# A change to a kernel

A Trainium2 kernel in raw Bass. Each change is traced through the code before it is run; then its result is given, and at the end why.

## The inputs

From the reference program:

~~~python
kernel_name = 'mk_seq_postln_d1_jaxref_r4_c8ba6e'
~~~

The reference program's inputs, by name, type and shape:

~~~text
L0_attn_x: float32 [4, 1024, 512]
L0_attn_Wk: float32 [512, 512]
L0_attn_bk: float32 [512]
L0_attn_Wv: float32 [512, 512]
L0_attn_bv: float32 [512]
L0_attn_Wr: float32 [512, 512]
L0_attn_br: float32 [512]
L0_attn_Wo: float32 [512, 512]
L0_attn_bo: float32 [512]
L0_attn_tmk: float32 [1, 1, 512]
L0_attn_tmv: float32 [1, 1, 512]
L0_attn_tmr: float32 [1, 1, 512]
L0_attn_time_decay: float32 [512]
L0_attn_time_first: float32 [512]
L0_ffn_wg: float32 [512, 8]
L0_ffn_W: float32 [8, 512, 512]
L0_ffn_b: float32 [8, 512]
~~~

## The kernel

This version passes the check below. Parts that the changes do not touch are left out, as marked.

~~~python
from contextlib import ExitStack
import concourse.bass as bass
from concourse import mybir
ALU = mybir.AluOpType
ACT = mybir.ActivationFunctionType
AX_X = mybir.AxisListType.X
F32 = mybir.dt.float32
F32R = mybir.dt.float32r
I32 = mybir.dt.int32
U32 = mybir.dt.uint32
P = 128
BATCH, TIME, H = 4, 1024, 512
EXPERTS = 8
CH = H // P
TB = 512
HALVES = TIME // TB
BLOCKS = BATCH * HALVES
PAIRS = CH // 2
CHUNKS = BLOCKS * CH
TPB = TB // P
TOKENS = BATCH * TIME
TILES = TOKENS // P
SORTED = TILES + EXPERTS - 1
LISTS = SORTED + SORTED % 2
RING = 6
PART = 8
ID_RING = 2 * RING
AHEAD = 5
EPS = 1e-5
EXPONENT_CAP = 27.0
SIGMOID_CAP = 2.0 ** 80
LN_SHIFT = 60
LN2 = 0.6931471805599453
# ... lines 34 to 42 stand in the diff
        eng.wait_ge(sem, value)
class Block:
    def __init__(self, i, batch, half, prev=True, prev2=True, last=False):
        self.i, self.batch, self.half = i, batch, half
        self.prev, self.prev2, self.last = prev, prev2, last
# ... lines 48 to 55 left out
def build(nc, x, xT, w_square, w_experts, vectors, bo, b_experts, wg, out):
    x1_rows = nc.dram_tensor("x1_rows", [TOKENS + 1, H], F32, kind="Internal").ap()
    with ExitStack() as ctx:
        cursor = [0]
        def place(name, shape, dtype, at=None):
            size = 4
            for n in shape[1:]:
                size *= n
            size = (size + 31) // 32 * 32
            offset = cursor[0] if at is None else at
            if at is None:
# ... lines 67 to 81 stand in the diff
        xb = place("xb", [P, CH, TB + 1], F32)
        temps_at = cursor[0]
        ee = place("ee", [P, 2, 2, TB], F32)
# ... lines 85 to 88 left out
        state = place("state", [P, 2, 3, TB + 1], F32)
        cursor[0] = max(cursor[0], temps_at + 4 * 11 * 1024)
        rows_at = cursor[0]
# ... lines 92 to 98 stand in the diff
        wgs = place("wgs", [P, CH, EXPERTS], F32)
        wdec = place("wdec", [P, CH], F32)
        uw = place("uw", [P, CH], F32)
        nbr = place("nbr", [P, CH], F32)
        cap_u = place("cap_u", [P, CH], F32)
        start_state = place("start_state", [P, CH, 3], F32)
        carry = place("carry", [P, CH, 3], F32)
        bn = place("bn", [P, TPB, 6], F32)
        stats = place("stats", [P, TPB, 2], F32)
        rstd = place("rstd", [P, TPB], F32)
        nmr = place("nmr", [P, TPB], F32)
# ... lines 110 to 117 stand in the diff
        iota_q = place("iota_q", [P, P], F32)
# ... lines 119 to 125 left out
        assert cursor[0] <= nc.sbuf_usable_end, cursor[0]
# ... lines 127 to 154 stand in the diff
        work = place("work", [P, EXPERTS, TILES], F32)
# ... lines 156 to 164 left out
# ... lines 165 to 171 stand in the diff
        empty = place("empty", [P, SORTED], F32)
        ids = place("ids", [P, SORTED], U32)
        id_now = place("id_now", [P, ID_RING, 1], U32)
        bn2 = place("bn2", [P, RING, 6], F32)
# ... lines 176 to 183 stand in the diff
        rb = ctx.enter_context(nc.psum_tensor("rb", [P, TB], F32))
        y_ps = ctx.enter_context(nc.psum_tensor("y_ps", [P, 2, H], F32))
        t_ps = ctx.enter_context(nc.psum_tensor("t_ps", [P, CH, P], F32))
        lg_ps = ctx.enter_context(nc.psum_tensor("lg_ps", [P, TILES, EXPERTS], F32))
        y_banks = [y_ps[:, 0, :], y_ps[:, 1, :], kb[:], rb[:]]
        turn_banks = [vb[:], eb[:], t_ps[:].rearrange("p c q -> p (c q)"), kb[:]]
        vb_turned = vb[:].rearrange("p (c q) -> p c q", c=CH)
        list_ps = lg_ps[:].rearrange("p t e -> p (t e)")[:, 0:3 * LISTS]
        turned_ps = [t_ps[:], kb[:].rearrange("p (c q) -> p c q", c=CH)]
        def sem(name):
            return ctx.enter_context(nc.semaphore(name))
        waits_passed = sem("waits_passed")
# ... lines 196 to 202 stand in the diff
        x_loaded, x_padded, diffed, mixed_f32 = sem("x_loaded"), sem("x_padded"), sem("diffed"), sem("mixed_f32")
        mixed_hi, mixed_lo = sem("mixed_hi"), sem("mixed_lo")
        k_filled, v_filled, r_filled = sem("k_filled"), sem("v_filled"), sem("r_filled")
# ... lines 206 to 216 left out
        row_stored = [sem(f"row_stored{j}") for j in range(TPB)]
        y_filled, y_taken, bn_done, stats_done = sem("y_filled"), sem("y_taken"), sem("bn_done"), sem("stats_done")
        row_turned, x1T_moved = sem("row_turned"), sem("x1T_moved")
        var_ln, rstd_ready, nmr_ready, x1_ready = sem("var_ln"), sem("rstd_ready"), sem("nmr_ready"), sem("x1_ready")
        logits_done = sem("logits_done")
        route_const, routed, hot_ready, shifted = sem("route_const"), sem("routed"), sem("hot_ready"), sem("shifted")
# ... lines 223 to 232 stand in the diff
        scattered = [sem(f"scattered{n}") for n in range(RING)]
        def wait_apart(eng, sem, value):
            if not isinstance(value, int) or value > 0:
# ... lines 236 to 246 stand in the diff
        x1_v = x1_rows[0:TOKENS, :].rearrange("(n p) h -> n p h", p=P)
        w_v = w_square.rearrange("m (c p) o -> m p c o", p=P)
        we_v = w_experts.rearrange("e (c p) o -> e p c o", p=P)
        out_v = out.rearrange("b t h -> (b t) h")
        @block.sync
        def _(sp):
# ... lines 253 to 257 left out
            def load_rows(n, tiles, first=False):
                for j in tiles:
                    if not first:
                        wait_apart(sp, row_turned, n * TPB + (j + 1 - TPB))
                        wait_apart(sp, row_stored[j], n * 16)
                    sp.dma_start(rows[:, j], x_v[n * TPB + j]).then_inc(row_loaded[j], 16)
            def store_rows(n, tiles):
# ... lines 265 to 273 stand in the diff
                    wait_apart(sp, mixed_f32, i * 6 + 6)
# ... lines 275 to 288 stand in the diff
            for hp in range(2):
                half = slice(2 * hp, 2 * hp + 2)
                sp.dma_start(xb[:, half, 1:], xT_v[0, :, half, 0:TB]).then_inc(x_first[hp], 16)
# ... lines 292 to 299 stand in the diff
            sp.dma_start(wgs[:], wg.rearrange("(c p) e -> p c e", p=P)).then_inc(wg_loaded, 16)
            sp.wait_ge(consts_set, 1)
            sp.dma_start(x1_rows[TOKENS:TOKENS + 1, :], zero_row[:]).then_inc(zero_stored, 16)
# ... lines 303 to 323 stand in the diff
                g = i * CH + c
                if m == K:
                    bank, filled = kb[:], k_filled
                    wait(pe, d_ready, g)
                elif m == V:
                    bank, filled = vb[:], v_filled
                    wait(pe, evn_ready, g)
                else:
                    bank, filled = rb[:], r_filled
# ... lines 333 to 336 left out
                if first and m != K:
                    pe.wait_ge(w_lo, m + 2)
                o = c * P
                k = 0
                for h in range(CH):
                    if first and m == K and h % 2 == 0:
# ... lines 343 to 349 stand in the diff
            def bias_out(bank):
                pe.matmul(bank, ones[:], bo2[:], start=True, stop=False)
            def project_out(n, half, j):
                pe.wait_ge(wkv_done, n * 2 + 2)
# ... lines 354 to 360 stand in the diff
                    mm = pe.matmul(y_ps[:, j % 2, :], rw[:, half, c, j * P:(j + 1) * P], w_o[:, c, :],
                                   start=False, stop=(c == CH - 1))
                mm.then_inc(y_filled, 1)
            def turn_rows(n, j, bank=t_ps):
                pe.wait_ge(x1_ready, n * TPB + (j + 1))
                for c in range(CH):
                    mm = pe.transpose(bank[:, c, :], rows[:, j, c * P:(c + 1) * P], ident[:])
# ... lines 368 to 452 left out
            logits_before(3)
# ... lines 454 to 460 stand in the diff
                if j + 1 < TPB:
                    turn_last(j + 1)
                pe.wait_ge(x1T_moved, last * TPB + (j + 1))
                for c in range(CH):
                    mm = pe.matmul(lg_ps[:, last * TPB + j, :], x1T_last[:, j, c, :], wgs[:, c, :], start=(c == 0), stop=(c == CH - 1))
# ... lines 466 to 472 left out
            for t in range(TILES):
# ... lines 474 to 476 left out
                mm = pe.matmul(list_ps, place_q[:, t, :], place_list[:, t].rearrange("p w k -> p (w k)"),
                               start=(t == 0), stop=(t == TILES - 1))
# ... lines 479 to 505 stand in the diff
                for n in range(RING):
# ... lines 507 to 512 left out
        @block.scalar
# ... lines 514 to 520 stand in the diff
                act.wait_ge(r_filled, g + 1)
                act.activation(rb[:], rb[:], ACT.Exp, bias=nbr[:, c:c + 1], scale=-1.0).then_inc(er_ready, 1)
# ... lines 523 to 576 left out
            def norm(n, h):
                act.wait_ge(nmr_ready, n * 2 + (h + 1))
                for j in range(2 * h, 2 * h + 2):
                    act.activation(rows[:, j], rows[:, j], ACT.Identity, bias=nmr[:, j:j + 1],
                                   scale=rstd[:, j:j + 1]).then_inc(x1_ready, 1)
# ... lines 582 to 591 stand in the diff
            def step(s):
                i, m, m2 = s.i, s.i - 1, s.i - 2
                after = (1 - s.half, s.batch + s.half)
# ... lines 595 to 623 left out
                if not s.last:
                    mix_hi(i + 1, K, 1)
# ... lines 626 to 634 stand in the diff
                    enter_q(0, *after)
# ... lines 636 to 641 left out
# ... lines 642 to 649 stand in the diff
                if not s.last:
                    if s.half == 0:
# ... lines 652 to 665 left out
# ... lines 666 to 685 stand in the diff
# ... lines 686 to 691 left out
            last = BLOCKS - 1
            move_turned(last - 1, 0)
# ... lines 694 to 712 stand in the diff
                act.activation(x1T_last[:, j], turn_banks[j].rearrange("p (c q) -> p c q", c=CH), ACT.Copy).then_inc(x1T_moved, 1)
            norm_last(0)
# ... lines 715 to 732 stand in the diff
                act.wait_ge(var2_ln, k + 1)
                act.activation(rstd2[:, n:n + 1], rstd2[:, n:n + 1], ACT.Exp, scale=-0.5).then_inc(rstd2_ready, 1)
# ... lines 735 to 759 stand in the diff
# ... lines 760 to 762 left out
                pool.tensor_tensor(ee[:, p, b, :], ee[:, p, b, :], state[:, b, SB, 0:TB], ALU.add).then_inc(den_added, 1)
                pool.wait_ge(a_scanned, g + 1)
                pool.tensor_tensor(evn[:, p, b, :], evn[:, p, b, :], state[:, b, SA, 0:TB], ALU.add).then_inc(num_added, 1)
            def step(s):
# ... lines 767 to 771 left out
# ... lines 772 to 792 stand in the diff
            rc.append(pool.iota(iota_q[:], pattern=[[1, P]], base=0, channel_multiplier=0, allow_small_or_imprecise_dtypes=True))
            rc.append(pool.iota(steps[:], pattern=[[0, EXPERTS], [P, TILES]], base=0, channel_multiplier=0, allow_small_or_imprecise_dtypes=True))
            rc.append(pool.iota(iota_k[:], pattern=[[1, LISTS]], base=0, channel_multiplier=0, allow_small_or_imprecise_dtypes=True))
# ... lines 796 to 819 stand in the diff
                part_shape = [P, PART, 2, LISTS]
# ... lines 821 to 827 stand in the diff
                pool.indirect_dma_start(
                    out=xg[:, m % RING, :], out_offset=None, in_=x1_rows[:, :],
                    in_offset=bass.IndirectOffsetOnAxis(ap=id_now[:, m, :], axis=0)).then_inc(gathered[m % RING], 16)
# ... lines 831 to 855 left out
        def _(dve):
            def difference(n, batch=None):
# ... lines 858 to 862 left out
                dve.tensor_tensor(diff[:], xb[:, :, 1:], xb[:, :, 0:TB], ALU.subtract).then_inc(diffed, 1)
            def mix_matrix(n, m, hp):
                if not (isinstance(n, int) and n == 0 and m == K):
# ... lines 866 to 872 stand in the diff
            def running_max(i, c):
                g = i * CH + c
                dve.wait_ge(k_filled, g + 1)
# ... lines 876 to 934 left out
            def add_rows(n, j, bank=None):
                dve.wait_ge(row_loaded[j], n * 16 + 16)
                dve.wait_ge(y_filled, n * TPB + (j + 1))
                dve.tensor_tensor(rows[:, j], rows[:, j], y_ps[:, j % 2, :] if bank is None else bank, ALU.add).then_inc(y_taken, 1)
# ... lines 939 to 943 left out
            def statistics(n, j):
                dve.wait_ge(y_taken, n * TPB + (j + 3))
                dve.bn_stats(bn[:, j, :], rows[:, j]).then_inc(bn_done, 1)
# ... lines 947 to 1027 left out
            cs = [dve.memset(zero_row[:], 0.0), dve.memset(start_state[:], 0.0),
# ... lines 1029 to 1052 stand in the diff
            for hp in range(2):
                half = slice(2 * hp, 2 * hp + 2)
                dve.wait_ge(x_first[hp], 16)
                dve.tensor_tensor(diff[:, half], xb[:, half, 1:], xb[:, half, 0:TB], ALU.subtract).then_inc(diffed, 1)
                dve.wait_ge(diffed, hp + 1)
# ... lines 1058 to 1065 stand in the diff
            dve.tensor_tensor(b_split[:, LO], b_raw[:], b_split[:, HI].bitcast(F32), ALU.subtract).then_inc(b_lo, 1)
            mix_matrix(0, V, 0)
            mix_matrix(0, V, 1)
            first_lo(V, 0)
# ... lines 1070 to 1076 stand in the diff
            walk(dve, step, dve.Fori)
            last = BLOCKS - 1
# ... lines 1079 to 1082 left out
            def shift_last(j):
                dve.wait_ge(rstd_ready, last * 2 + (j + 1))
# ... lines 1085 to 1097 stand in the diff
                ins.then_inc(routed, 1)
# ... lines 1099 to 1136 left out
            dve.tensor_tensor(place_k[:], over(dest_f[:, 0, :, None], [P, TILES, LISTS]),
                              over(iota_k[:, None, :], [P, TILES, LISTS]), ALU.is_equal).then_inc(tile_placed, 1)
            dve.wait_ge(tile_placed, 1)
            dve.tensor_tensor(place_list[:, :, 0, :], place_k[:], over(token1[:, :, None], [P, TILES, LISTS]), ALU.mult)
            for t in range(0, TILES, PART):
# ... lines 1142 to 1172 stand in the diff
                dve.bn_aggr(stats2[:, n, :], bn2[:, n, :]).then_inc(stats2_done, 1)
            def shift2(k, n):
# ... lines 1175 to 1199 stand in the diff
    from concourse.bass_utils import run_bass_kernel_spmd
# ... lines 1201 to 1220 left out
~~~

## The check

Each version is built for the chip and then run in the instruction-level simulator with its race detector on. The run must end, and the outputs must be finite and agree with the reference within bounds. A version can fail by a data race, a semaphore race, a deadlock, NaN or inf, wrong values, a read of memory that it has not written, or a refusal by the build. The simulator fills memory that was never written with NaN and refuses most reads of bytes that still belong to an earlier tile.

## Change 1, to the kernel above

~~~diff
--- before.py
+++ after.py
@@ -34,9 +34,7 @@
 START = -1e30
 K, V, R, O = range(4)
 HI, LO = range(2)
-EXPERT_ORDER = (0, 3, 1, 4, 2, 5, 6, 7)
 SQ, SA, SB = range(3)
-BIAS_ROWS = 2 * EXPERTS
 VEC_BK, VEC_BV, VEC_BR, VEC_MK, VEC_MV, VEC_MR, VEC_DECAY, VEC_FIRST = range(8)
 def wait(eng, sem, value):
     if not isinstance(value, int) or value > 0:
@@ -67,15 +65,20 @@
                 cursor[0] += size
             return nc.alloc_sbuf_tensor_at(name, shape, dtype, offset=offset)
         base = nc.sbuf_base + (-nc.sbuf_base) % 32
-        cursor[0] = base
-        mat = 2 * CH * H * 4
-        w_kvr = place("w_kvr", [P, 3, 2, CH, H], F32R)
-        mixed = place("mixed", [P, 3, 2, CH, TB], F32R)
+        half_mat = CH * H * 4
+        mat = 2 * half_mat
+        part_at = {("w", K): base, ("x", K): base + mat, ("x", V): base + 2 * mat, ("w", V): base + 3 * mat,
+                   ("w", R): base + 4 * mat, ("x", R): base + 5 * mat}
+        w_kvr = [place(f"w_kvr{m}", [P, 2, CH, H], F32R, at=part_at["w", m]) for m in (K, V, R)]
+        mixed = [place(f"mixed{m}", [P, 2, CH, TB], F32R, at=part_at["x", m]) for m in (K, V, R)]
+        unsplit = [place(f"unsplit{m}", [P, 2, CH, TB], F32, at=part_at["x", m]) for m in (K, V, R)]
+        w_e = place("w_e", [P, EXPERTS, CH, H], F32, at=base)
+        assert EXPERTS * half_mat == 4 * mat
+        cursor[0] = base + 6 * mat
+        rw = place("rw", [P, HALVES, CH, TB], F32)
         w_o = place("w_o", [P, CH, H], F32)
-        rw = place("rw", [P, HALVES, CH, TB], F32)
-        cursor[0] = base + 8 * mat
-        w_e_bytes = EXPERTS * mat
-        unsplit = place("unsplit", [P, 3, 2, CH, TB], F32, at=base + 3 * mat)
+        pad_at = cursor[0]
+        cursor[0] += 4 * 4 * H
         diff_at = cursor[0]
         diff = place("diff", [P, CH, TB], F32)
         xb_at = cursor[0]
@@ -92,7 +95,6 @@
         rows = place("rows", [P, TPB, H], F32)
         x1T_at = cursor[0]
         x1T = place("x1T", [P, CH, P], F32)
-        bias_rows = place("bias_rows", [P, H], F32R)
         bo2 = place("bo2", [P, H], F32R)
         ident = place("ident", [P, P], F32)
         vec = place("vec", [P, 8, CH], F32)
@@ -110,8 +112,6 @@
         eps_t = place("eps_t", [P, 1], F32)
         cap_t = place("cap_t", [P, 1], F32)
         cap27 = place("cap27", [P, 1], F32)
-        part = place("part", [P, 1], F32)
-        part8 = place("part8", [P, 1], F32)
         behind = place("behind", [P, P], F32R)
         ones = place("ones", [P, P], F32R)
         one_t = place("one_t", [P, 1], F32)
@@ -127,28 +127,21 @@
         filled = place("filled", [P, P], F32, at=x1T_at)
         w_raw = [place(f"w_raw{m}", [P, CH, H], F32, at=at)
                  for m, at in enumerate((temps_at, temps_at + 4 * 4 * TB, temps_at + 4 * 8 * TB))]
-        raw_at = base + 7 * mat
-        b_raw = place("b_raw", [EXPERTS + 1, H], F32, at=raw_at)
-        b_split = place("b_split", [EXPERTS + 1, 2, H], F32R, at=raw_at + 4 * H)
-        zero_row = place("zero_row", [1, H], F32, at=raw_at + 4 * 3 * H)
-        w_e = place("w_e", [P, EXPERTS, 2, CH, H], F32R, at=base)
-        assert w_e_bytes == diff_at - base
-        we_raw = [place(f"we_raw{n}", [P, CH, H], F32, at=at) for n, at in enumerate((diff_at, xb_at))]
-        xgT = place("xgT", [P, 3, 2, CH, P], F32R, at=diff_at)
-        assert 4 * 3 * 2 * CH * P <= temps_at - diff_at
+        b_raw = place("b_raw", [1, H], F32, at=pad_at)
+        b_split = place("b_split", [1, 2, H], F32R, at=pad_at + 4 * H)
+        zero_row = place("zero_row", [1, H], F32, at=pad_at + 4 * 3 * H)
+        rows_last = place("rows_last", [P, TPB, H], F32, at=diff_at)
+        b_all = place("b_all", [P, EXPERTS, H], F32, at=part_at["w", R])
+        cursor[0] = part_at["x", R]
+        xg = place("xg", [P, RING, H], F32)
+        yo = place("yo", [P, RING, H], F32)
+        xgT = place("xgT", [P, 3, CH, P], F32)
+        assert cursor[0] <= part_at["x", R] + 2 * mat
         x1T_last = place("x1T_last", [P, TPB, CH, P], F32, at=temps_at)
         cursor[0] = temps_at
         place_q = place("place_q", [P, TILES, P], F32R)
         place_k = place("place_k", [P, TILES, LISTS], F32)
-        xg_at = cursor[0]
         place_list = place("place_list", [P, TILES, 3, LISTS], F32R)
-        arrays_at = cursor[0]
-        cursor[0] = temps_at
-        yo = place("yo", [P, RING, H], F32)
-        assert cursor[0] <= xg_at
-        xg = place("xg", [P, RING, H], F32, at=xg_at)
-        assert xg_at + 4 * RING * H <= rows_at
-        cursor[0] = arrays_at
         lg = place("lg", [P, TILES, EXPERTS], F32)
         hot = place("hot", [P, EXPERTS, TILES], F32R)
         gate_e = place("gate_e", [P, TILES, EXPERTS], F32)
@@ -165,7 +158,7 @@
         starts = place("starts", [P, EXPERTS], F32)
         after = place("after", [P, SORTED, EXPERTS], F32)
         assert cursor[0] <= rows_at, (cursor[0], rows_at)
-        cursor[0] = rows_at
+        cursor[0] = xb_at
         tile_e = place("tile_e", [P, SORTED], F32)
         tile_ei = place("tile_ei", [P, SORTED], I32)
         gates = place("gates", [P, SORTED], F32)
@@ -176,8 +169,7 @@
         stats2 = place("stats2", [P, RING, 2], F32)
         rstd2 = place("rstd2", [P, RING], F32)
         nmr2 = place("nmr2", [P, RING], F32)
-        sel_e = place("sel_e", [P, 3, P], F32R)
-        assert cursor[0] <= rows_at + 4 * (TPB * H + CH * P), cursor[0] - rows_at
+        assert cursor[0] <= temps_at, cursor[0] - temps_at
         kb = ctx.enter_context(nc.psum_tensor("kb", [P, TB], F32))
         eb = ctx.enter_context(nc.psum_tensor("eb", [P, TB], F32))
         vb = ctx.enter_context(nc.psum_tensor("vb", [P, TB], F32))
@@ -196,7 +188,7 @@
         vec_loaded, w_loaded = sem("vec_loaded"), {n: sem(f"w_loaded{n}") for n in (V, R, O)}
         x_first, w_k_loaded = [sem(f"x_first{n}") for n in range(2)], [sem(f"w_k_loaded{n}") for n in range(2)]
         bias_zero = sem("bias_zero")
-        b_loaded, wg_loaded, bias_moved, zero_stored = sem("b_loaded"), sem("wg_loaded"), sem("bias_moved"), sem("zero_stored")
+        wg_loaded, bias_moved, zero_stored = sem("wg_loaded"), sem("bias_moved"), sem("zero_stored")
         consts_set, decay_exp, vec_ready = sem("consts_set"), sem("decay_exp"), sem("vec_ready")
         w_hi, w_lo, b_hi, b_lo = sem("w_hi"), sem("w_lo"), sem("b_hi"), sem("b_lo")
         ident_zero, ident_ready, bo_loaded = sem("ident_zero"), sem("ident_ready"), sem("bo_loaded")
@@ -223,10 +215,9 @@
         tile_placed, gate_split, gate_placed = sem("tile_placed"), sem("gate_split"), sem("gate_placed")
         gate_exp, counted, placed, listed = sem("gate_exp"), sem("counted"), sem("placed"), sem("listed")
         ids_ready, tiles_ready = sem("ids_ready"), sem("tiles_ready")
-        we_loaded = [sem(f"we_loaded{n}") for n in range(2)]
-        we_hi, we_lo = sem("we_hi"), [sem(f"we_lo{n}") for n in range(2)]
+        we_loaded, biases_loaded, last_loaded = sem("we_loaded"), sem("biases_loaded"), sem("last_loaded")
         id_set, gathered = sem("id_set"), [sem(f"gathered{n}") for n in range(RING)]
-        turned, turned_hi, turned_lo, sel_set = sem("turned"), sem("turned_hi"), sem("turned_lo"), sem("sel_set")
+        turned, turned_moved, bias_added = sem("turned"), sem("turned_moved"), sem("bias_added")
         expert_filled, bn2_done, stats2_done = sem("expert_filled"), sem("bn2_done"), sem("stats2_done")
         var2_ln, rstd2_ready, nmr2_ready, out_ready = (
             sem("var2_ln"), sem("rstd2_ready"), sem("nmr2_ready"), sem("out_ready"))
@@ -236,11 +227,6 @@
                 eng.wait_ge(sem, value)
                 if not isinstance(value, int):
                     eng.sem_inc(waits_passed, 1)
-        def expert_lo(eng, q):
-            e = EXPERT_ORDER[q]
-            eng.wait_ge(we_hi, q + 1)
-            eng.tensor_tensor(w_e[:, e, LO], we_raw[q % 2][:], w_e[:, e, HI].bitcast(F32),
-                              ALU.subtract).then_inc(we_lo[q % 2], 1)
         block = ctx.enter_context(nc.Block())
         xT_v = xT.rearrange("b (c p) t -> b p c t", p=P)
         x_v = x.rearrange("b (n p) h -> (b n) p h", p=P)
@@ -265,9 +251,9 @@
                 for j in tiles:
                     wait_apart(sp, x1_ready, n * TPB + (j + 1))
                     sp.dma_start(x1_v[n * TPB + j], rows[:, j]).then_inc(row_stored[j], 16)
-            def load_expert(q):
-                wait(sp, we_lo[q % 2], q // 2)
-                sp.dma_start(we_raw[q % 2][:], we_v[EXPERT_ORDER[q]]).then_inc(we_loaded[q % 2], 16)
+            def load_experts(experts):
+                for e in experts:
+                    sp.dma_start(w_e[:, e], we_v[e]).then_inc(we_loaded, 16)
             def step(s):
                 i, m = s.i, s.i - 1
                 if not s.last:
@@ -275,14 +261,17 @@
                     load_x(i + 1, s.batch + s.half, 1 - s.half)
                 else:
                     sp.wait_ge(mixed_f32, BLOCKS * 6)
-                    load_expert(0)
-                    load_expert(1)
+                    for j in range(TPB):
+                        sp.dma_start(rows_last[:, j], x_v[i * TPB + j]).then_inc(last_loaded, 16)
                 if not s.prev:
                     load_rows(0, range(TPB), first=True)
                 if s.prev2:
                     load_rows(m, (0, 1))
                     store_rows(i - 2, (2, 3))
                     load_rows(m, (2, 3))
+                if s.last:
+                    sp.wait_ge(k_filled, CHUNKS)
+                    load_experts(range(EXPERTS // 2))
                 if s.prev:
                     store_rows(m, (0, 1))
             sp.dma_start(vec[:], vectors).then_inc(vec_loaded, 16)
@@ -292,8 +281,7 @@
             for hp in range(2):
                 half = slice(2 * hp, 2 * hp + 2)
                 sp.dma_start(w_raw[K][:, half], w_v[K][:, half]).then_inc(w_k_loaded[hp], 16)
-            sp.dma_start(b_raw[0:EXPERTS, :], b_experts).then_inc(b_loaded, 16)
-            sp.dma_start(b_raw[EXPERTS:EXPERTS + 1, :], bo).then_inc(bo_loaded, 16)
+            sp.dma_start(b_raw[:], bo).then_inc(bo_loaded, 16)
             for n in (V, R):
                 sp.dma_start(w_raw[n][:], w_v[n]).then_inc(w_loaded[n], 16)
             sp.dma_start(w_o[:], w_v[O]).then_inc(w_loaded[O], 16)
@@ -303,21 +291,17 @@
             sp.wait_ge(b_lo, 1)
             sp.wait_ge(bias_zero, 1)
             for s in range(2):
-                sp.dma_start(bias_rows[s * EXPERTS:(s + 1) * EXPERTS, :].bitcast(F32),
-                             b_split[0:EXPERTS, s, :].bitcast(F32)).then_inc(bias_moved, 16)
-                sp.dma_start(bo2[s:s + 1, :].bitcast(F32),
-                             b_split[EXPERTS:EXPERTS + 1, s, :].bitcast(F32)).then_inc(bias_moved, 16)
+                sp.dma_start(bo2[s:s + 1, :].bitcast(F32), b_split[:, s, :].bitcast(F32)).then_inc(bias_moved, 16)
             walk(sp, step, sp.Fori)
-            load_expert(2)
-            load_rows(BLOCKS - 1, (0, 1))
-            load_expert(3)
+            sp.wait_ge(v_filled, CHUNKS)
+            load_experts(range(EXPERTS // 2, EXPERTS))
+            sp.wait_ge(r_filled, CHUNKS)
+            sp.dma_start(b_all[:].rearrange("p e o -> p (e o)"),
+                         b_experts.rearrange("e o -> (e o)").partition_broadcast(P)).then_inc(biases_loaded, 16)
             store_rows(BLOCKS - 2, (2, 3))
-            load_rows(BLOCKS - 1, (2, 3))
-            load_expert(4)
-            load_expert(5)
-            store_rows(BLOCKS - 1, range(TPB))
-            for q in range(6, EXPERTS):
-                load_expert(q)
+            for j in range(TPB):
+                sp.wait_ge(x1_ready, (BLOCKS - 1) * TPB + (j + 1))
+                sp.dma_start(x1_v[(BLOCKS - 1) * TPB + j], rows_last[:, j]).then_inc(row_stored[j], 16)
         @block.tensor
         def _(pe):
             def project(i, m, c):
@@ -343,7 +327,7 @@
                         pe.wait_ge(w_lo, h // 2 + 1)
                         pe.wait_ge(mixed_lo, h // 2 + 1)
                     for a, bb in ((HI, HI), (HI, LO), (LO, HI)):
-                        mm = pe.matmul(bank, w_kvr[:, m, a, h, o:o + P], mixed[:, m, bb, h, :],
+                        mm = pe.matmul(bank, w_kvr[m][:, a, h, o:o + P], mixed[m][:, bb, h, :],
                                        start=(k == 0), stop=(k == 3 * CH - 1))
                         k += 1
                 mm.then_inc(filled, 1)
@@ -354,7 +338,7 @@
                 pe.wait_ge(y_taken, n * TPB + (j + 1))
                 if isinstance(n, int) and n == 0 and j == 0:
                     pe.wait_ge(w_loaded[O], 16)
-                    pe.wait_ge(bias_moved, 64)
+                    pe.wait_ge(bias_moved, 32)
                     pe.wait_ge(route_const, 1)
                 bias_out(y_ps[:, j % 2, :])
                 for c in range(CH):
@@ -454,7 +438,7 @@
             def turn_last(j):
                 pe.wait_ge(x1_ready, last * TPB + (j + 1))
                 for c in range(CH):
-                    mm = pe.transpose(turn_banks[j][:, c * P:(c + 1) * P], rows[:, j, c * P:(c + 1) * P], ident[:])
+                    mm = pe.transpose(turn_banks[j][:, c * P:(c + 1) * P], rows_last[:, j, c * P:(c + 1) * P], ident[:])
                 mm.then_inc(row_turned, 1)
             turn_last(0)
             for j in range(TPB):
@@ -479,27 +463,23 @@
             mm.then_inc(listed, 1)
             def turn(k, r, n):
                 pe.wait_ge(gathered[n], r * 16 + 16)
-                wait(pe, turned_lo, k - 1)
+                wait(pe, turned_moved, k - 1)
                 for c in range(CH):
                     mm = pe.transpose(turned_ps[n % 2][:, c, :], xg[:, n, c * P:(c + 1) * P], ident[:])
                 mm.then_inc(turned, 1)
             def expert(k, n):
                 parity, third = n % 2, n % 3
                 e = pe.value_load(tile_ei[0:1, bass.ds(k, 1)], min_val=0, max_val=EXPERTS - 1)
-                pe.wait_ge(turned_lo, k + 1)
-                pe.wait_ge(sel_set, k + 1)
+                pe.wait_ge(turned_moved, k + 1)
                 pe.wait_ge(y_taken, k + (TILES + 1))
-                pe.matmul(y_ps[:, parity, :], sel_e[:, third, :], bias_rows[:], start=True, stop=False)
                 for c in range(CH):
-                    for a, bb in ((HI, HI), (HI, LO), (LO, HI)):
-                        mm = pe.matmul(y_ps[:, parity, :], xgT[:, third, a, c, :],
-                                       w_e[:, bass.ds(e, 1), bb, c, :].rearrange("p u o -> p (u o)"),
-                                       start=False, stop=(c == CH - 1 and (a, bb) == (LO, HI)))
+                    mm = pe.matmul(y_ps[:, parity, :], xgT[:, third, c, :],
+                                   w_e[:, bass.ds(e, 1), c, :].rearrange("p u o -> p (u o)"),
+                                   start=(c == 0), stop=(c == CH - 1))
                 mm.then_inc(expert_filled, 1)
             pe.wait_ge(tiles_ready, 1)
             pe.wait_ge(ids_ready, 1)
-            for n in range(2):
-                pe.wait_ge(we_lo[n], EXPERTS // 2)
+            pe.wait_ge(we_loaded, EXPERTS * 16)
             turn(0, 0, 0)
             turn(1, 0, 1)
             with pe.Fori(0, SORTED // RING) as r:
@@ -514,7 +494,7 @@
         def _(act):
             def mix_hi(n, m, hp):
                 act.wait_ge(mixed_f32, n * 6 + (2 * m + hp + 1))
-                act.activation(mixed[:, m, HI, 2 * hp:2 * hp + 2, :], unsplit[:, m, LO, 2 * hp:2 * hp + 2, :],
+                act.activation(mixed[m][:, HI, 2 * hp:2 * hp + 2, :], unsplit[m][:, LO, 2 * hp:2 * hp + 2, :],
                                ACT.Copy).then_inc(mixed_hi, 1)
             def gate_r(i, c):
                 g = i * CH + c
@@ -582,10 +562,6 @@
             def move_turned(n, j, bank=t_ps):
                 act.wait_ge(row_turned, n * TPB + (j + 1))
                 act.activation(x1T[:], bank[:], ACT.Copy).then_inc(x1T_moved, 1)
-            def expert_hi(q):
-                e = EXPERT_ORDER[q]
-                act.wait_ge(we_loaded[q % 2], q // 2 * 16 + 16)
-                act.activation(w_e[:, e, HI], we_raw[q % 2][:], ACT.Copy).then_inc(we_hi, 1)
             def weight(i, c):
                 weight_arg(i, c)
                 weight_now(i, c)
@@ -626,9 +602,6 @@
                 if s.prev2:
                     move_turned(m2, 2)
                 reciprocal_guess(i, 0)
-                if s.last:
-                    act.wait_ge(k_filled, CHUNKS)
-                    expert_hi(0)
                 if s.half == 0:
                     keep(i, 2)
                 if not s.last:
@@ -642,8 +615,6 @@
                 if not s.last:
                     mix_hi(i + 1, V, 0)
                     mix_hi(i + 1, V, 1)
-                else:
-                    expert_hi(1)
                 gate_r(i, 2)
                 if s.prev:
                     deviation(m, 0)
@@ -666,20 +637,19 @@
             act.activation(wdec[:], vec[:, VEC_DECAY, :], ACT.Exp).then_inc(decay_exp, 1)
             for hp in range(2):
                 act.wait_ge(w_k_loaded[hp], 16)
-                act.activation(w_kvr[:, K, HI, 2 * hp:2 * hp + 2], w_raw[K][:, 2 * hp:2 * hp + 2], ACT.Copy).then_inc(w_hi, 1)
+                act.activation(w_kvr[K][:, HI, 2 * hp:2 * hp + 2], w_raw[K][:, 2 * hp:2 * hp + 2], ACT.Copy).then_inc(w_hi, 1)
             mix_hi(0, K, 0)
             mix_hi(0, K, 1)
-            act.wait_ge(b_loaded, 16)
             act.wait_ge(bo_loaded, 16)
             act.activation(b_split[:, HI], b_raw[:], ACT.Copy).then_inc(b_hi, 1)
             act.wait_ge(w_loaded[V], 16)
-            act.activation(w_kvr[:, V, HI], w_raw[V][:], ACT.Copy).then_inc(w_hi, 1)
+            act.activation(w_kvr[V][:, HI], w_raw[V][:], ACT.Copy).then_inc(w_hi, 1)
             mix_hi(0, V, 0)
             mix_hi(0, V, 1)
             act.wait_ge(w_loaded[R], 16)
-            act.activation(w_kvr[:, R, HI], w_raw[R][:], ACT.Copy).then_inc(w_hi, 1)
+            act.activation(w_kvr[R][:, HI], w_raw[R][:], ACT.Copy).then_inc(w_hi, 1)
             act.wait_ge(consts_set, 1)
-            act.wait_ge(vec_ready, 6)
+            act.wait_ge(vec_ready, 4)
             enter_q(0, 0, 0)
             enter_q(1, 0, 0)
             enter_ab(0, 0, 0, 0)
@@ -694,19 +664,17 @@
             move_turned(last - 1, 1)
             reciprocal_guess(last, 1)
             deviation(last - 1, 1)
-            expert_hi(2)
             norm(last - 1, 1)
             move_turned(last - 1, 2)
             act.wait_ge(logits_done, last * TPB - 1)
             move_turned(last - 1, 3, vb_turned)
-            expert_hi(3)
             def norm_last(j):
                 act.wait_ge(stats_done, last * TPB + (j + 1))
                 act.activation(rstd[:, j:j + 1], stats[:, j, 1:2], ACT.Ln, bias=eps_t[:]).then_inc(var_ln, 1)
                 act.wait_ge(var_ln, last * 2 + (j + 1))
                 act.activation(rstd[:, j:j + 1], rstd[:, j:j + 1], ACT.Exp, scale=-0.5).then_inc(rstd_ready, 1)
                 act.wait_ge(nmr_ready, last * 2 + (j + 1))
-                act.activation(rows[:, j], rows[:, j], ACT.Identity, bias=nmr[:, j:j + 1],
+                act.activation(rows_last[:, j], rows_last[:, j], ACT.Identity, bias=nmr[:, j:j + 1],
                                scale=rstd[:, j:j + 1]).then_inc(x1_ready, 1)
             def move_last(j):
                 act.wait_ge(row_turned, last * TPB + (j + 1))
@@ -715,18 +683,13 @@
             for j in range(1, TPB):
                 norm_last(j)
                 move_last(j - 1)
-            expert_hi(4)
             move_last(TPB - 1)
             act.wait_ge(shifted, 1)
             act.activation(gate_e[:], lg[:], ACT.Exp).then_inc(gate_exp, 1)
-            expert_hi(5)
-            act.wait_ge(y_filled, TILES)
-            expert_hi(6)
-            expert_hi(7)
-            def turned_split_hi(k, n):
+            def move_gathered(k, n):
                 act.wait_ge(turned, k + 1)
                 wait(act, expert_filled, k - 2)
-                act.activation(xgT[:, n % 3, HI], turned_ps[n % 2], ACT.Copy).then_inc(turned_hi, 1)
+                act.activation(xgT[:, n % 3], turned_ps[n % 2], ACT.Copy).then_inc(turned_moved, 1)
             def norm2(k, n):
                 act.wait_ge(stats2_done, k + 1)
                 act.activation(rstd2[:, n:n + 1], stats2[:, n, 1:2], ACT.Ln, bias=eps_t[:]).then_inc(var2_ln, 1)
@@ -735,25 +698,23 @@
                 act.wait_ge(nmr2_ready, k + 1)
                 act.activation(yo[:, n], yo[:, n], ACT.Identity, bias=nmr2[:, n:n + 1],
                                scale=rstd2[:, n:n + 1]).then_inc(out_ready, 1)
-            for n in range(2):
-                act.wait_ge(we_lo[n], EXPERTS // 2)
             for k in range(3):
-                turned_split_hi(k, k)
+                move_gathered(k, k)
             rounds = (SORTED - 3) // RING
             with act.Fori(0, rounds) as r:
                 for n in range(RING):
-                    turned_split_hi(r * RING + (n + 3), (n + 3) % RING)
+                    move_gathered(r * RING + (n + 3), (n + 3) % RING)
                     norm2(r * RING + n, n)
             for k in range(rounds * RING, SORTED):
                 if k + 3 < SORTED:
-                    turned_split_hi(k + 3, (k + 3) % RING)
+                    move_gathered(k + 3, (k + 3) % RING)
                 norm2(k, k % RING)
         @block.gpsimd
         def _(pool):
             def mix_lo(n, m, hp):
                 pool.wait_ge(mixed_hi, n * 6 + (2 * m + hp + 1))
-                pool.tensor_tensor(mixed[:, m, LO, 2 * hp:2 * hp + 2, :], unsplit[:, m, LO, 2 * hp:2 * hp + 2, :],
-                                   mixed[:, m, HI, 2 * hp:2 * hp + 2, :].bitcast(F32),
+                pool.tensor_tensor(mixed[m][:, LO, 2 * hp:2 * hp + 2, :], unsplit[m][:, LO, 2 * hp:2 * hp + 2, :],
+                                   mixed[m][:, HI, 2 * hp:2 * hp + 2, :].bitcast(F32),
                                    ALU.subtract).then_inc(mixed_lo, 1)
             def leave(i, c):
                 g = i * CH + c
@@ -772,21 +733,15 @@
                 if not s.last:
                     mix_lo(i + 1, K, 0)
                     mix_lo(i + 1, K, 1)
-                else:
-                    expert_lo(pool, 0)
                 leave(i, 2)
                 if not s.last:
                     mix_lo(i + 1, V, 0)
                     mix_lo(i + 1, V, 1)
-                else:
-                    expert_lo(pool, 1)
                 leave(i, 3)
             pool.memset(ident[:], 0.0).then_inc(ident_zero, 1)
             pool.wait_ge(ident_zero, 1)
             pool.affine_select(out=ident[:], in_=ident[:], compare_op=ALU.not_equal, fill=1.0, base=0,
                                pattern=[[-1, P]], channel_multiplier=1).then_inc(ident_ready, 1)
-            pool.iota(part[:], pattern=[[0, 1]], base=0, channel_multiplier=1,
-                      allow_small_or_imprecise_dtypes=True).then_inc(ident_zero, 1)
             rc = []
             rc.append(pool.memset(filled[:], 0.0))
             rc.append(pool.memset(segment[:], 1.0))
@@ -796,24 +751,22 @@
             rc.append(pool.iota(token1[:], pattern=[[P, TILES]], base=1, channel_multiplier=1, allow_small_or_imprecise_dtypes=True))
             rc.append(pool.iota(rank8[:], pattern=[[-1, EXPERTS]], base=EXPERTS, channel_multiplier=0, allow_small_or_imprecise_dtypes=True))
             rc[-1].then_inc(ident_zero, 1)
-            pool.wait_ge(ident_zero, 3)
+            pool.wait_ge(ident_zero, 2)
             pool.memset(segment[:, :, 0:1], 0.0)
             pool.affine_select(out=behind[:], in_=filled[:], compare_op=ALU.is_gt, fill=-1.0, base=0,
                                pattern=[[1, P]], channel_multiplier=-1).then_inc(ident_zero, 1)
+            pool.wait_ge(ident_zero, 3)
+            pool.memset(filled[:], 1.0).then_inc(ident_zero, 1)
             pool.wait_ge(ident_zero, 4)
-            pool.memset(filled[:], 1.0).then_inc(ident_zero, 1)
-            pool.wait_ge(ident_zero, 5)
             pool.tensor_copy(ones[:], filled[:]).then_inc(route_const, 1)
             for hp in range(2):
                 pool.wait_ge(w_hi, hp + 1)
                 half = slice(2 * hp, 2 * hp + 2)
-                pool.tensor_tensor(w_kvr[:, K, LO, half], w_raw[K][:, half], w_kvr[:, K, HI, half].bitcast(F32), ALU.subtract).then_inc(w_lo, 1)
+                pool.tensor_tensor(w_kvr[K][:, LO, half], w_raw[K][:, half], w_kvr[K][:, HI, half].bitcast(F32), ALU.subtract).then_inc(w_lo, 1)
             for m in (V, R):
                 pool.wait_ge(w_hi, m + 2)
-                pool.tensor_tensor(w_kvr[:, m, LO], w_raw[m][:], w_kvr[:, m, HI].bitcast(F32), ALU.subtract).then_inc(w_lo, 1)
+                pool.tensor_tensor(w_kvr[m][:, LO], w_raw[m][:], w_kvr[m][:, HI].bitcast(F32), ALU.subtract).then_inc(w_lo, 1)
             walk(pool, step, pool.Fori)
-            for q in (2, 3, 5):
-                expert_lo(pool, q)
             pool.wait_ge(gate_split, 1)
             pool.wait_ge(tile_placed, 1)
             for t in range(0, TILES, PART):
@@ -821,7 +774,6 @@
                 pool.tensor_tensor(place_list[:, t:t + PART, 1:3, :], place_k[:, t:t + PART, None, :].to_broadcast(part_shape),
                                    gate_parts[:, :, t:t + PART].rearrange("p w t -> p t w").bitcast(F32)[:, :, :, None].to_broadcast(part_shape),
                                    ALU.mult).then_inc(gate_placed, 1)
-            expert_lo(pool, 6)
             def gather(k, m):
                 pool.tensor_copy(id_now[:, m, :], ids[:, bass.ds(k, 1)]).then_inc(id_set, 1)
                 wait_apart(pool, id_set, k + 1)
@@ -866,7 +818,7 @@
                     dve.wait_ge(diffed, n + 2)
                 wait(dve, (k_filled, v_filled, r_filled)[m], n * CH)
                 for h in range(2 * hp, 2 * hp + 2):
-                    ins = dve.scalar_tensor_tensor(out=unsplit[:, m, LO, h, :], in0=diff[:, h, :],
+                    ins = dve.scalar_tensor_tensor(out=unsplit[m][:, LO, h, :], in0=diff[:, h, :],
                                                    scalar=vec[:, VEC_MK + m, h:h + 1], in1=xb[:, h, 0:TB],
                                                    op0=ALU.mult, op1=ALU.add)
                 ins.then_inc(mixed_f32, 1)
@@ -1029,24 +981,18 @@
                   dve.memset(eps_t[:], EPS), dve.memset(cap_t[:], -LN_SHIFT * LN2), dve.memset(cap27[:], EXPONENT_CAP),
                   dve.memset(one_t[:], 1.0)]
             cs[-1].then_inc(consts_set, 1)
-            dve.memset(bias_rows[:].bitcast(F32), 0.0)
             dve.memset(bo2[:].bitcast(F32), 0.0).then_inc(bias_zero, 1)
             dve.wait_ge(consts_set, 1)
-            dve.wait_ge(ident_zero, 2)
-            dve.tensor_scalar(part8[:], part[:], float(EXPERTS), float(EXPERTS), ALU.is_ge, ALU.mult).then_inc(vec_ready, 1)
-            dve.wait_ge(vec_ready, 1)
-            dve.tensor_tensor(part8[:], part[:], part8[:], ALU.subtract).then_inc(vec_ready, 1)
-            dve.wait_ge(vec_ready, 2)
             dve.wait_ge(vec_loaded, 16)
             dve.tensor_scalar(start_state[:, :, SQ], vec[:, VEC_BK, :], -1.0, START, ALU.mult, ALU.add)
             dve.tensor_scalar(nbr[:], vec[:, VEC_BR, :], -1.0, None, ALU.mult).then_inc(vec_ready, 1)
             dve.wait_ge(decay_exp, 1)
             dve.tensor_scalar(wdec[:], wdec[:], -1.0, None, ALU.mult).then_inc(vec_ready, 1)
+            dve.wait_ge(vec_ready, 2)
+            dve.tensor_tensor(uw[:], vec[:, VEC_FIRST, :], wdec[:], ALU.add).then_inc(vec_ready, 1)
+            dve.wait_ge(vec_ready, 3)
+            dve.tensor_scalar(cap_u[:], uw[:], -1.0, EXPONENT_CAP, ALU.mult, ALU.add).then_inc(vec_ready, 1)
             dve.wait_ge(vec_ready, 4)
-            dve.tensor_tensor(uw[:], vec[:, VEC_FIRST, :], wdec[:], ALU.add).then_inc(vec_ready, 1)
-            dve.wait_ge(vec_ready, 5)
-            dve.tensor_scalar(cap_u[:], uw[:], -1.0, EXPONENT_CAP, ALU.mult, ALU.add).then_inc(vec_ready, 1)
-            dve.wait_ge(vec_ready, 6)
             dve.sem_inc(y_taken, 2)
             dve.memset(xb[:, :, 0:1], 0.0).then_inc(x_padded, 1)
             dve.wait_ge(x_padded, 1)
@@ -1058,8 +1004,8 @@
                 mix_matrix(0, K, hp)
             def first_lo(m, hp):
                 dve.wait_ge(mixed_hi, 2 * m + hp + 1)
-                dve.tensor_tensor(mixed[:, m, LO, 2 * hp:2 * hp + 2, :], unsplit[:, m, LO, 2 * hp:2 * hp + 2, :],
-                                  mixed[:, m, HI, 2 * hp:2 * hp + 2, :].bitcast(F32), ALU.subtract).then_inc(mixed_lo, 1)
+                dve.tensor_tensor(mixed[m][:, LO, 2 * hp:2 * hp + 2, :], unsplit[m][:, LO, 2 * hp:2 * hp + 2, :],
+                                  mixed[m][:, HI, 2 * hp:2 * hp + 2, :].bitcast(F32), ALU.subtract).then_inc(mixed_lo, 1)
             first_lo(K, 0)
             first_lo(K, 1)
             dve.wait_ge(b_hi, 1)
@@ -1070,7 +1016,7 @@
             first_lo(V, 1)
             mix_matrix(0, R, 0)
             mix_matrix(0, R, 1)
-            dve.wait_ge(bias_moved, 64)
+            dve.wait_ge(bias_moved, 32)
             dve.wait_ge(zero_stored, 16)
             running_max(0, 0)
             distance(0, 0)
@@ -1085,13 +1031,15 @@
                 dve.scalar_tensor_tensor(out=nmr[:, j:j + 1], in0=stats[:, j, 0:1], scalar=-1.0, in1=rstd[:, j:j + 1],
                                          op0=ALU.mult, op1=ALU.mult).then_inc(nmr_ready, 1)
             for j in range(TPB):
-                add_rows(last, j, y_banks[j])
-                statistics(last, j)
+                dve.wait_ge(last_loaded, TPB * 16)
+                dve.wait_ge(y_filled, last * TPB + (j + 1))
+                dve.tensor_tensor(rows_last[:, j], rows_last[:, j], y_banks[j], ALU.add).then_inc(y_taken, 1)
+                dve.wait_ge(y_taken, last * TPB + (j + 3))
+                dve.bn_stats(bn[:, j, :], rows_last[:, j]).then_inc(bn_done, 1)
                 if j:
                     shift_last(j - 1)
                 aggregate(last, j)
             shift_last(TPB - 1)
-            expert_lo(dve, 4)
             chain = [0]
             def link(ins):
                 chain[0] += 1
@@ -1142,31 +1090,30 @@
                 part_shape = [P, PART, P]
                 dve.tensor_tensor(place_q[:, t:t + PART, :], over(dest_f[:, 1, t:t + PART, None], part_shape),
                                   over(iota_q[:, None, :], part_shape), ALU.is_equal).then_inc(placed, 1)
-            for j in range(TPB):
-                dve.wait_ge(row_stored[j], BLOCKS * 16)
             link(dve.tensor_tensor(after[:], over(iota_k[:, 0:SORTED, None], [P, SORTED, EXPERTS]),
                                    over(ends[:, None, :], [P, SORTED, EXPERTS]), ALU.is_ge))
             link(dve.tensor_reduce(tile_e[:], after[:], AX_X, ALU.add))
             link(dve.tensor_scalar(tile_e[:], tile_e[:], float(EXPERTS - 1), None, ALU.min))
             dve.tensor_copy(tile_ei[:], tile_e[:]).then_inc(tiles_ready, 1)
-            expert_lo(dve, 7)
+            dve.wait_ge(tiles_ready, 1)
             dve.wait_ge(listed, 1)
             link(dve.tensor_scalar(empty[:], list_ps[:, 0:SORTED], 0.0, float(TOKENS + 1), ALU.is_equal, ALU.mult))
             dve.scalar_tensor_tensor(out=ids[:], in0=list_ps[:, 0:SORTED], scalar=-1.0, in1=empty[:],
                                      op0=ALU.add, op1=ALU.add).then_inc(ids_ready, 1)
             link(dve.tensor_copy(gates[:], list_ps[:, LISTS:LISTS + SORTED]))
             link(dve.tensor_tensor(gates[:], gates[:], list_ps[:, 2 * LISTS:2 * LISTS + SORTED], ALU.add))
-            def turned_split_lo(k, n):
-                dve.wait_ge(turned_hi, k + 1)
-                dve.tensor_tensor(xgT[:, n % 3, LO], turned_ps[n % 2], xgT[:, n % 3, HI].bitcast(F32), ALU.subtract).then_inc(turned_lo, 1)
-                wait(dve, expert_filled, k - 2)
-                dve.tensor_scalar(sel_e[:, n % 3], tile_e[:, bass.ds(k, 1)].to_broadcast([P, P]),
-                                  part8[:], None, ALU.is_equal).then_inc(sel_set, 1)
-            def add_gathered(k, r, n):
+            def add_bias(k, r, n):
+                dve.wait_ge(gathered[n], r * 16 + 16)
+                wait(dve, scattered[n], r * 16)
+                e = dve.value_load(tile_ei[0:1, bass.ds(k, 1)], min_val=0, max_val=EXPERTS - 1)
+                dve.scalar_tensor_tensor(out=yo[:, n], in0=b_all[:, bass.ds(e, 1), :].rearrange("p u o -> p (u o)"),
+                                         scalar=gates[:, bass.ds(k, 1)], in1=xg[:, n],
+                                         op0=ALU.mult, op1=ALU.add).then_inc(bias_added, 1)
+            def add_gathered(k, n):
                 dve.wait_ge(expert_filled, k + 1)
-                wait(dve, scattered[n], r * 16)
+                dve.wait_ge(bias_added, k + 1)
                 dve.scalar_tensor_tensor(out=yo[:, n], in0=y_ps[:, n % 2, :], scalar=gates[:, bass.ds(k, 1)],
-                                         in1=xg[:, n], op0=ALU.mult, op1=ALU.add).then_inc(y_taken, 1)
+                                         in1=yo[:, n], op0=ALU.mult, op1=ALU.add).then_inc(y_taken, 1)
                 dve.wait_ge(y_taken, k + (TILES + 3))
                 dve.bn_stats(bn2[:, n, :], yo[:, n]).then_inc(bn2_done, 1)
                 wait_apart(dve, bn2_done, k + 1)
@@ -1175,25 +1122,27 @@
                 dve.wait_ge(rstd2_ready, k + 1)
                 dve.scalar_tensor_tensor(out=nmr2[:, n:n + 1], in0=stats2[:, n, 0:1], scalar=-1.0, in1=rstd2[:, n:n + 1],
                                          op0=ALU.mult, op1=ALU.mult).then_inc(nmr2_ready, 1)
-            for k in range(3):
-                turned_split_lo(k, k)
-            add_gathered(0, 0, 0)
-            rounds = (SORTED - 3) // RING
+            dve.wait_ge(biases_loaded, 16)
+            add_bias(0, 0, 0)
+            add_bias(1, 0, 1)
+            add_gathered(0, 0)
+            rounds = (SORTED - 2) // RING
             def step(r, n):
-                turned_split_lo(r * RING + (n + 3), (n + 3) % RING)
-                shift2(r * RING + n, n)
-                add_gathered(r * RING + (n + 1), r + (n + 1) // RING, (n + 1) % RING)
+                k = r * RING + n
+                add_bias(k + 2, r + (n + 2) // RING, (n + 2) % RING)
+                shift2(k, n)
+                add_gathered(k + 1, (n + 1) % RING)
             for n in range(RING):
                 step(0, n)
             with dve.Fori(1, rounds) as r:
                 for n in range(RING):
                     step(r, n)
             for k in range(rounds * RING, SORTED):
-                if k + 3 < SORTED:
-                    turned_split_lo(k + 3, (k + 3) % RING)
+                if k + 2 < SORTED:
+                    add_bias(k + 2, (k + 2) // RING, (k + 2) % RING)
                 shift2(k, k % RING)
                 if k + 1 < SORTED:
-                    add_gathered(k + 1, (k + 1) // RING, (k + 1) % RING)
+                    add_gathered(k + 1, (k + 1) % RING)
 def kernel(**inputs):
     import numpy as np
     import concourse.bacc as bacc
~~~

### Trace

1. Hunks in order.
- Constants: EXPERT_ORDER and BIAS_ROWS go.
- Layout: `w_kvr`, `mixed`, `unsplit` become per-matrix lists at `part_at`. `w_e` is F32 at `base`, then `rw`, `w_o` and a pad.
- `bias_rows`, `part`, `part8`, `sel_e`, `we_raw` go. `rows_last` sits at `diff_at`, `b_all` on w R, `xg`/`yo`/`xgT` from x R. The small routing arrays move to `xb_at`.
- Semaphores: `we_loaded`, `biases_loaded`, `last_loaded`, `turned_moved`, `bias_added` replace the split ones.
- sync: expert loads are gated by k/v/r_filled; last rows go through `rows_last`.
- PE: plain F32 expert matmuls, 4 per tile.
- ACT: `expert_hi` goes; `move_gathered` comes.
- Pool: `expert_lo` and one iota go; ident_zero is renumbered.
- DVE: vec_ready renumbered, `add_bias` new, row_stored waits and `turned_split_lo` removed.

2. Bytes per partition. `half_mat` = 4*512*4 = 8192 and `mat` = 16384. `w_e` is 8*8192 = 65536 = 4 mat, covering w K, x K, x V, w V. `rw` fills base+6 mat to 7 mat, `w_o` runs to 7.5 mat, and the pad of 8192 ends at 8 mat, the old `diff_at`. The pad holds 2048+4096+2048 = 8192 exactly. Total use falls, since `bias_rows` goes.

3. `xg` and `yo` take 12288 each and `xgT` 6144: 30720, against the asserted 32768. That exceeds x R by 14336 bytes and lands on `rw`. Is `rw` still read by then? `yo` is written after `gathered`, `xgT` after `turned`. The turns follow, in PE program order, all output projections, and matmuls complete in program order. `ids_ready` follows `dve.wait_ge(listed, 1)`, also after them. Closed by the `turned` and `listed` chain.

4. Arrays at `xb_at`: five of 160 bytes, then 64+160+64+32+32, so 1152 of 8224. `xb` was last read by the DVE mixing of block 7, earlier on the DVE that now writes `tile_e`. `rows_last` is 4*2048 = 8192, exactly `diff`, and its load follows `sp.wait_ge(mixed_f32, BLOCKS * 6)`, the last reader of `diff`.

5. Expert loads. Experts 0..3 cover base to base+2 mat, w K and x K. `sp.wait_ge(k_filled, CHUNKS)` (32) means every K projection has read them. Experts 4..7 cover x V and w V, after `v_filled` 32. `b_all` is 16384 bytes on w R after `r_filled` 32. No mixing of block 8 exists to write there again. PE waits `we_loaded` 8*16 = 128, which needs all eight loads; DVE waits `biases_loaded` 16.

6. Could the new wait on the sync queue deadlock? Before it the queue has issued the rows of block 6. After it come only stores of block 6 rows. Their completion used to gate `load_rows(7)`; block 7 now loads into `rows_last` beforehand. K projections need none of those stores. The V and R waits precede stores only, so no cycle is visible.

7. `row_stored[j]`: blocks 0..6 give 112, the last store gives 128. Two stores may now be in flight on one semaphore. The Trainium skill's DMA page warns that a partial wait may then pass early. The 112 wait of `load_rows(7)` is gone, and a wait for 128 needs both in full.

8. Counts. vec_ready: nbr 1, wdec 2, wait 2, uw 3, wait 3, cap_u 4; ACT waits 4. ident_zero: ident 1, rc 2, wait 2, behind 3, wait 3, filled 4, wait 4. bias_moved: two DMAs, 32, as PE and DVE wait. The bo2 memset alone still raises bias_zero.

9. Expert pipeline. Before experts y_taken is 34. expert(k) waits k+33, i.e. add_gathered(k-2) done, so the bank is free. turn(k) waits turned_moved k-1, so the move of k-2 is done. move_gathered(k) waits expert_filled k-2, so expert k-3 has released its third. For k=5 the values are 38, 4 and 3, each consistent.

10. DVE loop. add_bias 0 and 1 precede; rounds = 37//6 = 6. Step k=0 adds the bias of 2; k=4 uses slot 0 with r=1, waiting gathered[0] 32 and scattered[0] 16. The loop ends at k=35 with add_bias(37); the tail k=36 does 38, while 37 and 38 do none. All 39 get one. ACT: (39-3)//6 = 6 rounds, last move 38.

11. Does add_bias(k+2) wait on something later in its own queue? It needs scatter(k-4), whose nmr2 came from shift2(k-4), and gather(k+2), whose slot was freed by add_gathered(k-4). Both lie behind DVE at step k. ACT reaches norm2(k-4) after move_gathered(k-1), which needs turn(k-1) and expert k-4. The exact Pool order is left out, but every such dependence found is older.

12. Does a refilled `xg` slot outrun add_bias? The reuse wait is left out. If it follows y_taken, add_gathered(k) waits `bias_added` k+1 first, so the bias read is covered. The in-place `yo` read has the same wait. `tile_ei` on DVE follows `dve.wait_ge(tiles_ready, 1)`; `gates` goes through `link`.

13. Operands. add_bias has two SBUF inputs at partition 0, so the quadrant rule is met; add_gathered has one PSUM tensor input. F32 matmul already serves `w_o`. A 512-column fp32 output fills one bank. Values: gate*bias + x1, then + gate*product, the same sum as before; an empty slot takes the zero row.

14. Removed: DVE's `row_stored` wait for 128 before `tile_e`. It guarded reuse of `rows`, and those arrays no longer sit there. It also ordered the x1_rows stores ahead of `ids_ready`. Does the gather have its own wait on the stores? The Pool lines around the gather loop are left out, so this cannot be settled. No printed line shows Pool relying on DVE for it.

15. Other removed waits: ACT's `y_filled` TILES guarded the weight overlay on `w_o` and `rw`, which `w_e` no longer covers; PE's `we_lo` waits are replaced by `we_loaded`. `last_loaded` 64 needs all four loads before the adds.

16. Weighing: overlays, counts and loop ends agree. The riskiest new access is `xgT`/`yo` over `rw`, closed by `turned` and `listed`. The remaining risk is a DRAM race on x1_rows if Pool has no store wait of its own. A pass is the likelier forecast.

Verdict before the run: it passes the check (chance of passing: 76 in 100).

### Result

The version passed the check. It also gave the right result on a Trainium2 chip.

## Why change 1 passed

A near version failed with a data race:

~~~text
RaceCondition: Single-core race (core 0)
WRITE(tile_e_130) without proper synchronization with prior op READ(rows_69) that updates row_stored0 to 112, but this WRITE only waited on row_stored0 >= 96. The prior op is SDMA packets on HWDGE queue of SP (qSPDynamicHW) engines 0,1,2,3,4,5,6,7,8,9,10,11,12,13,14,15 (#80 on engine 0).
Prior Instruction I-407 :  SP DMACopy wait:S[x1_ready]>=25 out=[dt.float32@x1_rows_set+1572864:[[512, 128], [1, 512]]] in=[dt.float32@rows_69_set:[[2048, 128], [1, 512]]] queue=qSPDynamicHW mode=Copy oob_is_err=True cce_op=AluOpType.bypass single_packet=False ant_dge_precooked=True  update:S[row_stored0]+=16
[cut]
~~~

From that version to this one:

~~~diff
--- before.py
+++ after.py
@@ -159,5 +159,5 @@
         after = place("after", [P, SORTED, EXPERTS], F32)
         assert cursor[0] <= rows_at, (cursor[0], rows_at)
-        cursor[0] = rows_at
+        cursor[0] = xb_at
         tile_e = place("tile_e", [P, SORTED], F32)
         tile_ei = place("tile_ei", [P, SORTED], I32)
@@ -170,5 +170,5 @@
         rstd2 = place("rstd2", [P, RING], F32)
         nmr2 = place("nmr2", [P, RING], F32)
-        assert cursor[0] <= rows_at + 4 * (TPB * H + CH * P), cursor[0] - rows_at
+        assert cursor[0] <= temps_at, cursor[0] - temps_at
         kb = ctx.enter_context(nc.psum_tensor("kb", [P, TB], F32))
         eb = ctx.enter_context(nc.psum_tensor("eb", [P, TB], F32))
@@ -1095,6 +1095,4 @@
             link(dve.tensor_reduce(tile_e[:], after[:], AX_X, ALU.add))
             link(dve.tensor_scalar(tile_e[:], tile_e[:], float(EXPERTS - 1), None, ALU.min))
-            for j in range(TPB):
-                dve.wait_ge(row_stored[j], BLOCKS * 16)
             dve.tensor_copy(tile_ei[:], tile_e[:]).then_inc(tiles_ready, 1)
             dve.wait_ge(tiles_ready, 1)
~~~

The easiest place to break was the removed DVE wait on `row_stored[j]` for `BLOCKS * 16`, which had protected the routing arrays while they sat at `rows_at`. The line that makes its loss harmless is `cursor[0] = xb_at`.

In the near version `tile_e` started at `rows_at`, and the wait stood after the writes of `tile_e`, before `tile_ei`. I-407 waits for `x1_ready` 25 = 6*4+1, so it stores row tile 0 of block 6 from `rows` and raises `row_stored0` from 96 to 112. The `tile_e` write was ordered only behind 96. `x1_ready` shows that the row was normalised, not that the DMA had finished reading it. The rule, from the message and the DMA page, is that a compute write over a store's source must be ordered behind the store's completion, as the store's full increment shows.

Now the arrays take 1152 of the 8224 bytes at `xb_at`, in a buffer no row store reads. In the printed lines `xb` is last read by the mixing of block 7, gated by the K, V and R projections of block 6, earlier on the same DVE; `mixed_f32` reaches 48 there. `rows_last` fills exactly the 8192 bytes of `diff` and ends where `xb` begins. The x1_rows ordering ahead of the gathers rests on unprinted Pool lines; the run found no race.

The trace in hindsight. The forecast was right. Step 14 decided it, with step 4: the lost wait "guarded reuse of `rows`, and those arrays no longer sit there". Step 16 ranked `xgT`/`yo` over `rw` as riskiest; the near run shows the row-store reuse was the live one.

Step 6 is false in "After it come only stores of block 6 rows" and "the V and R waits precede stores only". After it also come eight expert loads, the `b_all` load and four block 7 stores. Its no-cycle conclusion stands, since the K, V and R projections need none of these.

Steps 11 and 12 in part, and the doubt in step 14, rested on left-out Pool lines. The pass settles that the simulator found no unordered gather of x1_rows and no early refill of `xg`. Other counts recompute correctly.

To carry over. When a completion wait on a DMA store is removed or moved below a write, check every buffer overlaid on that store's source, and its DRAM destination's readers; a semaphore saying the source data is ready does not say the store has read it.
